# A change to a kernel

A Trainium2 kernel in Tile for eight cores. Each change is traced through the code before it is run; then its result is given, and at the end why.

## The inputs

From the reference program:

~~~python
kernel_name = 'mk_xattn_ffn_d1_seqx_r8_deec02'
~~~

The reference program's inputs, by name, type and shape, before any split over the cores:

~~~text
x: bfloat16 [16, 64, 256]
ctx_512: bfloat16 [16, 64, 64]
L0_xattn_Wq: bfloat16 [2048, 256]
L0_xattn_w_kc_q: bfloat16 [16, 128, 192]
L0_xattn_w_kc_kv: bfloat16 [16, 128, 64]
L0_xattn_W_qr: bfloat16 [16, 192, 64]
L0_xattn_W_kr: bfloat16 [16, 64, 64]
L0_xattn_Wo: bfloat16 [256, 2048]
L0_ffn_router_w: bfloat16 [16, 256]
L0_ffn_expert_bias: bfloat16 [16]
L0_ffn_gate_proj: bfloat16 [16, 256, 224]
L0_ffn_up_proj: bfloat16 [16, 256, 224]
L0_ffn_down_proj: bfloat16 [16, 224, 256]
~~~

## The kernel

This version passes the check below.

~~~python
import numpy as np
from concourse import mybir
BF = mybir.dt.bfloat16
HF = mybir.dt.float16
F32 = mybir.dt.float32
ACT = mybir.ActivationFunctionType
ALU = mybir.AluOpType
AX = mybir.AxisListType
ENG = mybir.EngineType
CORES = ("core_a", "core_b", "hbm")
E, I, H = 16, 224, 256
def input_shard_spec():
    return {
        "x": (CORES, None, None),
        "ctx_512": (CORES, None, None),
        "L0_xattn_Wq": (CORES, None),
        "L0_xattn_w_kc_q": (CORES, None, None),
        "L0_xattn_w_kc_kv": (CORES, None, None),
        "L0_xattn_W_qr": (CORES, None, None),
        "L0_xattn_W_kr": (CORES, None, None),
        "L0_xattn_Wo": (None, CORES),
        "L0_ffn_gate_proj": (CORES, None, None),
        "L0_ffn_up_proj": (CORES, None, None),
    }
def _tables():
    inv = 1.0 / 10000.0 ** (np.arange(0, 64, 2, dtype=np.float32) / 64)
    f = np.arange(64, dtype=np.float32)[:, None] * inv[None, :]
    sin = np.repeat(np.sin(f), 2, axis=-1)
    cos = np.repeat(np.cos(f), 2, axis=-1)
    sin_signed = np.concatenate([-sin[:, :32], sin[:, 32:]], axis=1)
    rope = np.concatenate([cos, sin_signed], axis=1).astype(np.float32)
    rope = np.concatenate([rope, rope], axis=0)
    return rope
def kernel(tc, ins, outs):
    nc = tc.nc
    out = outs[0]
    rope_np = _tables()
    rope_d = nc.inline_tensor(rope_np, name="rope_tab")
    groups = [list(range(8))]
    def after(later, earlier, reason):
        tc.add_manual_dep(
            later.ins, earlier.ins.name,
            mybir.DependencyInfo(mybir.DependencyClass.Sync, mybir.DependencyReason.DATA), reason=reason,
        )
    from contextlib import ExitStack
    with ExitStack() as st:
        sb = st.enter_context(tc.tile_pool(name="sb", bufs=1))
        pp = st.enter_context(tc.psum_pool(name="pp", bufs=1))
        def ps(shape, dt, bank, name):
            return pp.tile(shape, dt, name=name, tag=f"bank{bank}")
        wq = sb.tile([128, 2, 256], BF, name="wq")
        wkcq = sb.tile([128, 2, 192], BF, name="wkcq")
        wqr = sb.tile([96, 2, 128], BF, name="wqr")
        wkr = sb.tile([64, 2, 64], BF, name="wkr")
        wkv = sb.tile([128, 2, 64], BF, name="wkv")
        wo = sb.tile([128, 2, 256], BF, name="wo")
        x_sb = sb.tile([128, 257], BF, name="x_sb")
        kv = sb.tile([128, 2, 64], BF, name="kv")
        rope = sb.tile([128, 128], F32, name="rope")
        ident_t = sb.tile([128, 128], BF, name="ident_t")
        rw = sb.tile([16, 256], BF, name="rw")
        bias = sb.tile([1, 16], BF, name="bias")
        lgu = [sb.tile([128, 2, 2, I], BF, name=n) for n in ("lgate", "lup")]
        gu_all = [[sb.tile([128, 2, 8 * I], BF, name=f"{n}{e}") for e in range(2)] for n in ("gate_all", "up_all")]
        down = [sb.tile([128, 7, 256], BF, name=f"down{g}") for g in range(4)]
        ones_bd = sb.tile([128, 2], HF, name="ones_bd")
        ident = ident_t[:]
        ident_h = sb.tile([128, 128], HF, name="ident_h")
        identh = ident_h[:]
        m_mine = [sb.tile([128, 128], HF, name=f"m_mine{j}") for j in range(2)]
        v_mine = sb.tile([128, 257], HF, name="v_mine")
        m_all = [sb.tile([128, 8, 128], HF, name=f"m_all{j}") for j in range(2)]
        v_all = sb.tile([128, 8, 257], HF, name="v_all")
        o_mine = sb.tile([128, 256], BF, name="o_mine")
        o_all = sb.tile([128, 8, 256], BF, name="o_all")
        eps = sb.tile([128, 1], F32, name="eps")
        ones_row = sb.tile([1, 128], BF, name="ones_row")
        bd = [sb.tile([128, 128], HF, name=f"bd{b}") for b in range(2)]
        junk = sb.tile([128, 512], BF, name="junk")
        cen = sb.tile([128, 2, 257], BF, name="cen")
        avg = sb.tile([128, 128], BF, name="avg")
        one = sb.tile([1, 1], F32, name="one")
        st.enter_context(tc.manual_schedule(engines={ENG.PE, ENG.Activation, ENG.DVE, ENG.SP}))
        gp, upj, dn = ins["L0_ffn_gate_proj"], ins["L0_ffn_up_proj"], ins["L0_ffn_down_proj"]
        nc.sync.dma_start(wq[:], ins["L0_xattn_Wq"].rearrange("(h k) c -> k h c", h=2))
        nc.scalar.dma_start(wkcq[:], ins["L0_xattn_w_kc_q"].rearrange("h k q -> k h q"))
        nc.sync.dma_start(wqr[:], ins["L0_xattn_W_qr"].rearrange("h (p j) r -> p h (j r)", j=2))
        nc.sync.dma_start(wkr[:], ins["L0_xattn_W_kr"].rearrange("h d r -> d h r"))
        nc.scalar.preload_act_table_set("natural_log_exp_and_others")
        dview = dn.rearrange("(r e) (ii b) h -> e r ii (b h)", e=2, b=7)
        def load_down(g, dep=None, ks=range(4)):
            for k in ks:
                ld = nc.sync.dma_start(
                    down[g][32 * k:32 * k + 32].rearrange("p b h -> p (b h)"), dview[g // 2, 4 * (g % 2) + k])
                if dep is not None:
                    after(ld, dep, "in order of use")
        nc.sync.dma_start(x_sb[:, 0:256], ins["x"].rearrange("b s c -> (b s) c"))
        def load_experts(w):
            nc.sync.dma_start(
                lgu[w][:].rearrange("p e j i -> p e (j i)"), (gp, upj)[w].rearrange("e (p j) i -> p e (j i)", j=2))
        load_down(0, None, (0, 1))
        load_experts(1)
        for hh in range(2):
            nc.sync.dma_start(kv[hh * 64:(hh + 1) * 64, :, :], ins["ctx_512"].rearrange("b l d -> l b d"))
        nc.sync.dma_start(rope[:], rope_d[:, :])
        nc.sync.dma_start(wo[:], ins["L0_xattn_Wo"].rearrange("(j p) k -> p j k", p=128))
        nc.sync.dma_start(wkv[:], ins["L0_xattn_w_kc_kv"].rearrange("h k d -> k h d"))
        load_experts(0)
        nc.gpsimd.memset(ident, 0.0)
        nc.gpsimd.affine_select(
            out=ident, in_=ident, compare_op=ALU.not_equal, fill=1.0, base=0, pattern=[[-1, 128]], channel_multiplier=1)
        nc.gpsimd.tensor_copy(identh, ident)
        nc.gpsimd.memset(ones_bd[:], 0.0)
        for hh in range(2):
            nc.gpsimd.memset(ones_bd[64 * hh:64 * hh + 64, hh:hh + 1], 1.0)
        nc.vector.memset(junk[:], 0.0)
        nc.vector.memset(eps[:], 1e-5)
        nc.vector.memset(ones_row[:], 0.5)
        nc.vector.memset(x_sb[:, 256:257], 0.0)
        nc.vector.memset(avg[:], 1.0 / 256)
        nc.vector.memset(one[:], 1.0)
        for b in range(2):
            nc.gpsimd.memset(bd[b][:], 0.0)
        nc.gpsimd.memset(cen[:], -1.0 / 256)
        for j in range(2):
            nc.gpsimd.affine_select(
                out=cen[:, j, 128 * j:128 * j + 128], in_=cen[:, j, 128 * j:128 * j + 128], compare_op=ALU.not_equal,
                fill=255.0 / 256, base=0, pattern=[[-1, 128]], channel_multiplier=1)
        nc.gpsimd.memset(cen[:, :, 256:257], 1.0 / 256)
        def warm(n, name, bank=7):
            jp = ps([128, 512], F32, bank, name)
            for _ in range(n):
                nc.tensor.matmul(jp[:], junk[:, 0:128], junk[:], start=True, stop=True)
        warm(6, "warm0")
        def ln_rstd(mv, rstd):
            nc.scalar.activation(rstd[:], mv[:, 1:2], ACT.Ln, bias=eps[:], scale=1.0)
            nc.scalar.activation(rstd[:], rstd[:], ACT.Exp, scale=-0.5)
        def ln_stats(src, name, defer=False):
            stats = sb.tile([128, 6], F32, name=name + "_st")
            mv = sb.tile([128, 2], F32, name=name + "_mv")
            nc.vector.bn_stats(stats[:], src)
            nc.vector.bn_aggr(mv[:], stats[:])
            rstd = sb.tile([128, 1], F32, name=name + "_rs")
            if not defer:
                ln_rstd(mv, rstd)
            return mv, rstd
        def ln_apply(src, mv, rstd, name):
            xh = sb.tile([128, 256], HF, name=name + "_xh")
            nc.vector.tensor_scalar(xh[:], src, mv[:, 0:1], rstd[:], op0=ALU.subtract, op1=ALU.mult)
            return xh
        pt_sb = sb.tile([96, 2, 2, 256], HF, name="pt_sb")
        wkcq_v = wkcq[:].rearrange("k h (p j) -> k h j p", j=2)
        pts = [ps([96, 2, 256], F32, 1 + h, f"pt{h}") for h in range(2)]
        def p_mm(h):
            for j in range(2):
                nc.tensor.matmul(pts[h][:, j, :], wkcq_v[:, h, j, :], wq[:, h, :], start=True, stop=True)
        p_mm(0)
        wT_p = ps([128, 4, 96], BF, 0, "wT_p")
        for h in range(2):
            nc.tensor.transpose(wT_p[:, h, :], wqr[:, h, :], ident[0:96, 0:96])
        for h in range(2):
            for j in range(2):
                nc.tensor.transpose(wT_p[64 * j:64 * j + 64, 2 + h, 0:64], wkr[:, h, :], ident[0:64, 0:64])
        p_mm(1)
        wT_sb = sb.tile([128, 4, 96], BF, name="wT_sb")
        nc.vector.tensor_copy(wT_sb[:, 0:2, :], wT_p[:, 0:2, :])
        nc.vector.tensor_copy(wT_sb[:, 2:4, 0:64], wT_p[:, 2:4, 0:64])
        nc.scalar.copy(pt_sb[:, 0], pts[0][:])
        nc.scalar.copy(pt_sb[:, 1], pts[1][:])
        a_ps = [ps([96, 2, 64], F32, bk, f"a_ps{bk}") for bk in (3, 6)]
        a_sb = sb.tile([96, 2, 2, 64], HF, name="a_sb")
        for j in range(2):
            sl = slice(64 * j, 64 * j + 64)
            for h in range(2):
                nc.tensor.matmul(a_ps[j][:, h, :], wT_sb[sl, h, :], wT_sb[sl, 2 + h, 0:64], start=True, stop=True)
        warm(1, "warm2")
        for j in range(2):
            nc.vector.tensor_copy(a_sb[:, j], a_ps[j][:])
        mv1, rstd1 = ln_stats(x_sb[:, 0:256], "ln1", defer=True)
        mp = [ps([128, 128], F32, bk, f"mp{bk}") for bk in (4, 7)]
        for jc in range(2):
            for h in range(2):
                for j in range(2):
                    nc.tensor.matmul(
                        mp[jc][:, 64 * h:64 * h + 64], pt_sb[:, h, j, 128 * jc:128 * jc + 128], a_sb[:, j, h, :],
                        start=(j == 0), stop=(j == 1))
        nc.scalar.copy(m_mine[0][:], mp[0][:])
        ln_rstd(mv1, rstd1)
        m_ready = nc.vector.tensor_copy(m_mine[1][:], mp[1][:])
        woT = [ps([128, 257], F32, bk, f"woT{bk}") for bk in (5, 3)]
        for h in range(2):
            for j in range(2):
                nc.tensor.matmul(woT[h][:], wo[:, j, 128 * h:128 * h + 128], cen[:, j, :], start=(j == 0), stop=(j == 1))
        warm(1, "warm3")
        xh1 = ln_apply(x_sb[:, 0:256], mv1, rstd1, "ln1")
        woT_sb = sb.tile([128, 2, 257], HF, name="woT_sb")
        for h in range(2):
            nc.scalar.copy(woT_sb[:, h], woT[h][:])
        xc = sb.tile([128, 256], HF, name="xc")
        xTp = ps([128, 2, 128], HF, 0, "xTp")
        for j in range(2):
            nc.tensor.transpose(xTp[:, j, :], xh1[:, 128 * j:128 * j + 128], identh)
        xT = sb.tile([128, 2, 128], HF, name="xT")
        nc.scalar.copy(xT[:], xTp[:])
        vp = ps([128, 257], F32, 6, "vp")
        for h in range(2):
            nc.tensor.matmul(vp[64 * h:64 * h + 64, :], wkv[:, h, :], woT_sb[:, h, :], start=True, stop=True)
        nc.scalar.copy(v_mine[:], vp[:])
        rc = sb.tile([128, 2, 64], F32, name="rc")
        rs = sb.tile([128, 2, 64], F32, name="rs")
        cosb = rope[:, 0:64].unsqueeze(1).broadcast_to([128, 2, 64])
        nc.vector.tensor_tensor(rc[:], kv[:], cosb, op=ALU.mult)
        for half in range(2):
            sinb = rope[:, 64 + 32 * half:96 + 32 * half].unsqueeze(1).broadcast_to([128, 2, 32])
            nc.vector.tensor_tensor(
                rs[:, :, 32 * half:32 * half + 32], kv[:, :, 32 - 32 * half:64 - 32 * half], sinb, op=ALU.mult
            )
        for b in range(2):
            for hh in range(2):
                sl = slice(64 * hh, 64 * hh + 64)
                nc.vector.tensor_tensor(bd[b][sl, sl], rc[sl, b, :], rs[sl, b, :], op=ALU.add)
        nc.vector.tensor_scalar(xc[:], x_sb[:, 0:256], mv1[:, 0:1], None, op0=ALU.subtract)
        bdT = sb.tile([128, 2, 128], HF, name="bdT")
        ga = [[t[:].rearrange("p j (r i) -> p j r i", r=8) for t in ts] for ts in gu_all]
        with tc.collective(
            replica_groups=groups, shared_outs=[m_all[0][:], m_all[1][:], v_all[:]] + [t[:] for ts in gu_all for t in ts], sems=7) as cc:
            n0 = [cc.remote_dma_broadcast_einops(
                m_all[j][:], m_mine[j][:], remote_sem=cc.sems[6 * j], repeat="R p f -> S p R f") for j in range(2)]
            n1 = cc.remote_dma_broadcast_einops(v_all[:], v_mine[:], remote_sem=cc.sems[1], repeat="R p f -> S p R f")
            ng = {}
            for e in range(2):
                for w in (1, 0):
                    ng[w, e] = sum(cc.remote_dma_broadcast_einops(
                        ga[w][e][:, j], lgu[w][:, e, j, :], remote_sem=cc.sems[2 + 2 * e + w], repeat="R p f -> S p R f")
                        for j in range(2))
            sent = cc.last_trigger
            for j in range(2):
                cc.wait_inc(cc.sems[6 * j], n0[j], acquire=[m_all[j][:]])
            cc.wait_inc(cc.sems[1], n1, acquire=[v_all[:]])
            for e in range(2):
                for w in range(2):
                    cc.wait_inc(cc.sems[2 + 2 * e + w], ng[w, e], acquire=[gu_all[w][e][:]])
        load_down(0, m_ready, (2, 3))
        for ld in (
            nc.sync.dma_start(rw[:], ins["L0_ffn_router_w"][:, :]),
            nc.sync.dma_start(bias[:], ins["L0_ffn_expert_bias"].rearrange("(o e) -> o e", o=1)),
        ):
            after(ld, m_ready, "exchange first")
        tT = sb.tile([128, 8, 128], HF, name="tT")
        stb, spb = [1, 2, 6, 7], [4, 5, 3, 0]
        tps = [ps([128, 2, 128], F32, stb[c], f"tp{c}") for c in range(4)]
        for j in range(2):
            for c in range(4):
                for k in range(2):
                    nc.tensor.matmul(
                        tps[c][:, k, :], m_all[j][:, 2 * c + k, :], xT[:, j, :], start=(j == 0 and k == 0), stop=(j == 1 and k == 1))
            if j == 0:
                bp = ps([128, 2, 128], HF, 3, "bp")
                for b in range(2):
                    nc.tensor.transpose(bp[:, b, :], bd[b][:], identh)
                nc.scalar.copy(bdT[:], bp[:])
        for c in range(4):
            if c % 2 == 0:
                nc.vector.tensor_copy(tT[:, 2 * c:2 * c + 2, :], tps[c][:])
            else:
                nc.scalar.copy(tT[:, 2 * c:2 * c + 2, :], tps[c][:])
        nmax = sb.tile([128, 16], HF, name="nmax")
        eT = sb.tile([128, 8, 128], HF, name="eT")
        rinv = sb.tile([128, 16], HF, name="rinv")
        cx = sb.tile([128, 8, 128], F32, name="cx")
        cT = sb.tile([128, 8, 128], HF, name="cT")
        sps, sts, smc = [None] * 4, [None] * 4, [None] * 4
        def pr(c):
            return slice(2 * c, 2 * c + 2)
        def score(c):
            sps[c] = ps([128, 2, 128], F32, spb[c], f"sp{c}")
            for k in range(2):
                for b in range(2):
                    nc.tensor.matmul(
                        sps[c][64 * b:64 * b + 64, k, :], tT[:, 2 * c + k, 64 * b:64 * b + 64], bdT[:, b, :], start=True, stop=True)
        def rowmax(c):
            nc.vector.tensor_reduce(
                nmax[:, 4 * c:4 * c + 4], sps[c][:].rearrange("p k (h l) -> p (k h) l", h=2), axis=AX.X, op=ALU.max, negate=True)
        def score_t(c):
            sts[c] = ps([128, 2, 128], F32, stb[c], f"sT{c}")
            for b in range(2):
                for h in range(2):
                    sl = slice(64 * h, 64 * h + 64)
                    nc.tensor.matmul(
                        sts[c][sl, :, 64 * b:64 * b + 64], bdT[:, b, sl], tT[:, pr(c), 64 * b:64 * b + 64],
                        start=(b == 0), stop=False)
        def expo(c):
            for k in range(2):
                for h in range(2):
                    n = 4 * c + 2 * k + h
                    nc.tensor.matmul(
                        sts[c][64 * h:64 * h + 64, k, :], nmax[:, n:n + 1].broadcast_to([128, 64]), identh,
                        start=False, stop=(k == 1))
            return nc.scalar.activation(eT[:, pr(c), :], sts[c][:], ACT.Exp)
        def sums(q):
            t = ps([128, 8], F32, (2, 7)[q], f"sums{q}")
            for k in range(4):
                nc.tensor.matmul(t[:, 2 * k:2 * k + 2], eT[:, 4 * q + k, :], ones_bd[:], start=True, stop=True)
            with nc.allow_low_precision("fp16 softmax normalizer"):
                nc.vector.reciprocal(rinv[:, 8 * q:8 * q + 8], t[:])
        def ctx(c):
            smc[c] = ps([128, 2, 128], F32, spb[c], f"smc{c}")
            for b in range(2):
                nc.tensor.matmul(
                    smc[c][:, :, 64 * b:64 * b + 64], bd[b][:], eT[:, pr(c), 64 * b:64 * b + 64], start=True, stop=True)
            nc.scalar.copy(cx[:, pr(c), :], smc[c][:])
        rbs = [None] * 2
        def rbc(q):
            rbs[q] = ps([128, 4, 128], F32, (6, 2)[q], f"rb{q}")
            for k in range(4):
                for h in range(2):
                    n = 8 * q + 2 * k + h
                    nc.tensor.matmul(
                        rbs[q][64 * h:64 * h + 64, k, :], rinv[:, n:n + 1].broadcast_to([128, 64]), identh,
                        start=True, stop=True)
        def norm(c):
            return nc.vector.tensor_tensor(cT[:, pr(c), :], rbs[c // 2][:, 2 * (c % 2):2 * (c % 2) + 2], cx[:, pr(c), :], op=ALU.mult)
        def out_t(c):
            for j in range(2):
                for k in (2 * c, 2 * c + 1):
                    nc.tensor.matmul(
                        ypT[j][:], v_all[:, k, 0:256].rearrange("p (c j) -> p j c", j=2)[:, j, :], cT[:, k, :],
                        start=False, stop=(k == 7))
        for c in range(4):
            score(c)
            rowmax(c)
        for c in range(4):
            score_t(c)
            expo(c)
        sums(0)
        ctx(0)
        ctx(1)
        sums(1)
        rbc(0)
        norm(0)
        ctx(2)
        ctx(3)
        rbc(1)
        rwT = sb.tile([128, 2, 16], BF, name="rwT")
        rwp = ps([128, 2, 16], BF, 4, "rwp")
        for j in range(2):
            nc.tensor.transpose(rwp[:, j, :], rw[:].rearrange("e (p j) -> e j p", j=2)[:, j, :], ident[0:16, 0:16])
        nc.scalar.mul(rwT[:], rwp[:], 0.5)
        ypT = [ps([128, 128], F32, bk, f"ypT{bk}") for bk in (1, 7)]
        for j in range(2):
            nc.tensor.matmul(
                ypT[j][:], xc[:].rearrange("t (p j) -> t j p", j=2)[:, j, :], identh, start=True, stop=False)
        for c in range(4):
            if c:
                nm = norm(c)
            out_t(c)
        load_down(1, nm)
        units = [(g, bs) for g in range(4) for bs in (range(0, 4), range(4, 7))]
        banks = [(2, 4), (7, 5), (1, 0)]
        gu, sgs, sus, aws = {}, {}, {}, {}
        def gate_up(u, which=(0, 1)):
            g, bs = units[u]
            for s in which:
                t = ps([128, 4, 128], F32, banks[u % 3][s], f"gu{u}_{s}")
                wv = gu_all[s][g // 2][:, :, 4 * I * (g % 2):4 * I * (g % 2 + 1)].rearrange("p j (q b) -> p j q b", b=7)
                for n, b in enumerate(bs):
                    for j in range(2):
                        nc.tensor.matmul(t[:, n, :], wv[:, j, :, b], (x2T, x1cT)[s][:, j, :], start=(j == 0), stop=(j == 1))
                gu[u, s] = t
        def act_gu(u, silu=True, dve=True):
            n = len(units[u][1])
            if silu:
                sgs[u] = sb.tile([128, 4, 128], BF, name=f"sg{u}")
                nc.scalar.activation(sgs[u][:, 0:n], gu[u, 0][:, 0:n], ACT.Silu)
            if dve:
                sus[u] = sb.tile([128, 4, 128], BF, name=f"su{u}")
                nc.vector.tensor_tensor(sus[u][:, 0:n], gu[u, 1][:, 0:n], sgs[u][:, 0:n], op=ALU.mult)
        def act_w(u):
            n = len(units[u][1])
            aws[u] = sb.tile([128, 4, 128], BF, name=f"aw{u}")
            nc.vector.tensor_tensor(
                aws[u][:, 0:n], sus[u][:, 0:n], wB[:, units[u][0], :].unsqueeze(1).broadcast_to([128, n, 128]), op=ALU.mult)
        def down_mm(u):
            g, bs = units[u]
            for n, b in enumerate(bs):
                nc.tensor.matmul(op[:], aws[u][:, n, :], down[g][:, b, :], start=(u == 0 and n == 0), stop=(u == 7 and n == 2))
        warm(2, "warm4", 5)
        x1cT = sb.tile([128, 2, 128], BF, name="x1cT")
        sq = sb.tile([128, 2, 128], BF, name="sq")
        for j in range(2):
            nc.scalar.activation(sq[:, j, :], ypT[j][:], ACT.Square)
            nc.vector.tensor_copy(x1cT[:, 1 - j, :], ypT[1 - j][:])
        varB = ps([128, 128], F32, 3, "varB")
        for j in range(2):
            nc.tensor.matmul(varB[:], avg[:], sq[:, j, :], start=(j == 0), stop=(j == 1))
        rstdB = sb.tile([128, 128], F32, name="rstdB")
        nc.scalar.activation(rstdB[:], varB[:], ACT.Ln, bias=eps[:], scale=1.0)
        nc.scalar.activation(rstdB[:], rstdB[:], ACT.Exp, scale=-0.5)
        nc.scalar.preload_act_table_set("silu_and_others")
        x2T = sb.tile([128, 2, 128], HF, name="x2T")
        for j in range(2):
            x2w = nc.vector.tensor_tensor(x2T[:, j, :], ypT[j][:], rstdB[:], op=ALU.mult)
        for g in (2, 3):
            load_down(g, x2w)
        warm(1, "warm5", 5)
        for u in range(3):
            gate_up(u, which=(1,))
        lp = ps([128, 16], F32, 3, "lp")
        for j in range(2):
            nc.tensor.matmul(lp[:], x2T[:, j, :], rwT[:, j, :], start=(j == 0), stop=False)
        nc.tensor.matmul(lp[:], ones_row[:], bias[:], start=False, stop=True)
        top = sb.tile([128, 8], F32, name="top")
        nc.vector.max(top[:], lp[:])
        th = sb.tile([128, 16], F32, name="th")
        nc.scalar.activation(th[:], lp[:], ACT.Tanh, bias=top[:, 0:1], scale=-1.0)
        mask = sb.tile([128, 16], F32, name="mask")
        nc.vector.tensor_scalar(mask[:], lp[:], top[:, 3:4], None, op0=ALU.is_ge)
        den = sb.tile([128, 16], F32, name="den")
        num = sb.tile([128, 16], F32, name="num")
        nc.vector.tensor_scalar(den[:], th[:], 1.0, None, op0=ALU.add)
        nc.vector.scalar_tensor_tensor(num[:], th[:], 1.0, mask[:], op0=ALU.subtract, op1=ALU.mult)
        nc.vector.reciprocal(den[:], den[:])
        wt = sb.tile([128, 16], BF, name="wt")
        sm = sb.tile([128, 1], F32, name="sm")
        nc.vector.scalar_tensor_tensor(wt[:], num[:], -1.0, den[:], op0=ALU.mult, op1=ALU.mult, accum_out=sm[:])
        rsm = sb.tile([128, 1], F32, name="rsm")
        wB = sb.tile([128, 4, 128], BF, name="wB")
        for u in range(3):
            gate_up(u, which=(0,))
        act_gu(0)
        act_gu(1, dve=False)
        yp = ps([128, 257], F32, 6, "yp")
        nc.tensor.matmul(yp[:], ident, x_sb[:], start=True, stop=False)
        for k in range(8):
            nc.tensor.matmul(yp[:], cT[:, k, :], v_all[:, k, :], start=False, stop=(k == 7))
        rsr = ps([128, 1], F32, 3, "rsr")
        nc.tensor.matmul(rsr[:], rstdB[0:1, :], one[:], start=True, stop=True)
        rstd2 = sb.tile([128, 1], F32, name="rstd2")
        nc.vector.tensor_copy(rstd2[:], rsr[:])
        wps = ps([128, 4, 128], F32, 3, "wps")
        for g in range(4):
            for k in range(4):
                e = 2 * (4 * (g % 2) + k) + g // 2
                nc.tensor.matmul(
                    wps[32 * k:32 * k + 32, g, :], wt[:, e:e + 1].broadcast_to([128, 32]), ident, start=True, stop=True)
        nc.scalar.copy(wB[:], wps[:])
        act_gu(1, silu=False)
        x1 = sb.tile([128, 256], F32, name="x1")
        ybar = sb.tile([128, 1], F32, name="ybar")
        nc.scalar.copy(ybar[:], yp[:, 256:257])
        nc.scalar.activation(x1[:], yp[:, 0:256], ACT.Identity, bias=ybar[:])
        op = ps([128, 256], F32, 6, "op")
        for u in range(8):
            if u > 1:
                act_gu(u)
            act_w(u)
            if u == 0:
                nc.vector.reciprocal(rsm[:], sm[:])
                nc.vector.tensor_tensor(rsm[:], rsm[:], rstd2[:], op=ALU.mult)
            if u < 5:
                gate_up(u + 3, which=(1, 0))
            down_mm(u)
        nc.vector.scalar_tensor_tensor(o_mine[:], op[:], rsm[:], x1[:], op0=ALU.mult, op1=ALU.add)
        with tc.collective(replica_groups=groups, shared_outs=[o_all[:]], sems=1) as cc:
            (s2,) = cc.sems
            n2 = cc.remote_dma_broadcast_einops(o_all[:], o_mine[:], remote_sem=s2, repeat="R p f -> S p R f")
            cc.wait_inc(s2, n2, acquire=[o_all[:]])
        nc.sync.dma_start(out.rearrange("(r b) s c -> (b s) r c", r=8), o_all[:])
~~~

## The check

Each version is built for the chip and then run in the instruction-level simulator with its race detector on. The run must end, and the outputs must be finite and agree with the reference within bounds. A version can fail by a data race, a semaphore race, a deadlock, NaN or inf, wrong values, a read of memory that it has not written, or a refusal by the build. The simulator fills memory that was never written with NaN and refuses most reads of bytes that still belong to an earlier tile. Tile gives a tile its slot at its first write; tiles of one tag take their slots in the order in which the code first writes them, while other ready work may be reordered; a deadlock over slots is found when the kernel is built.

## Change 1, to the kernel above

~~~diff
--- before.py
+++ after.py
@@ -96,7 +96,7 @@
                     after(ld, dep, "in order of use")
         nc.sync.dma_start(x_sb[:, 0:256], ins["x"].rearrange("b s c -> (b s) c"))
         def load_experts(w):
-            nc.sync.dma_start(
+            return nc.sync.dma_start(
                 lgu[w][:].rearrange("p e j i -> p e (j i)"), (gp, upj)[w].rearrange("e (p j) i -> p e (j i)", j=2))
         load_down(0, None, (0, 1))
         load_experts(1)
@@ -105,7 +105,6 @@
         nc.sync.dma_start(rope[:], rope_d[:, :])
         nc.sync.dma_start(wo[:], ins["L0_xattn_Wo"].rearrange("(j p) k -> p j k", p=128))
         nc.sync.dma_start(wkv[:], ins["L0_xattn_w_kc_kv"].rearrange("h k d -> k h d"))
-        load_experts(0)
         nc.gpsimd.memset(ident, 0.0)
         nc.gpsimd.affine_select(
             out=ident, in_=ident, compare_op=ALU.not_equal, fill=1.0, base=0, pattern=[[-1, 128]], channel_multiplier=1)
@@ -146,8 +145,8 @@
             return mv, rstd
         def ln_apply(src, mv, rstd, name):
             xh = sb.tile([128, 256], HF, name=name + "_xh")
-            nc.vector.tensor_scalar(xh[:], src, mv[:, 0:1], rstd[:], op0=ALU.subtract, op1=ALU.mult)
-            return xh
+            ins_ = nc.vector.tensor_scalar(xh[:], src, mv[:, 0:1], rstd[:], op0=ALU.subtract, op1=ALU.mult)
+            return xh, ins_
         pt_sb = sb.tile([96, 2, 2, 256], HF, name="pt_sb")
         wkcq_v = wkcq[:].rearrange("k h (p j) -> k h j p", j=2)
         pts = [ps([96, 2, 256], F32, 1 + h, f"pt{h}") for h in range(2)]
@@ -192,7 +191,8 @@
             for j in range(2):
                 nc.tensor.matmul(woT[h][:], wo[:, j, 128 * h:128 * h + 128], cen[:, j, :], start=(j == 0), stop=(j == 1))
         warm(1, "warm3")
-        xh1 = ln_apply(x_sb[:, 0:256], mv1, rstd1, "ln1")
+        xh1, xh1w = ln_apply(x_sb[:, 0:256], mv1, rstd1, "ln1")
+        after(load_experts(0), xh1w, "exchange first")
         woT_sb = sb.tile([128, 2, 257], HF, name="woT_sb")
         for h in range(2):
             nc.scalar.copy(woT_sb[:, h], woT[h][:])
@@ -240,12 +240,12 @@
             for e in range(2):
                 for w in range(2):
                     cc.wait_inc(cc.sems[2 + 2 * e + w], ng[w, e], acquire=[gu_all[w][e][:]])
-        load_down(0, m_ready, (2, 3))
+        load_down(0, xh1w, (2, 3))
         for ld in (
             nc.sync.dma_start(rw[:], ins["L0_ffn_router_w"][:, :]),
             nc.sync.dma_start(bias[:], ins["L0_ffn_expert_bias"].rearrange("(o e) -> o e", o=1)),
         ):
-            after(ld, m_ready, "exchange first")
+            after(ld, xh1w, "exchange first")
         tT = sb.tile([128, 8, 128], HF, name="tT")
         stb, spb = [1, 2, 6, 7], [4, 5, 3, 0]
         tps = [ps([128, 2, 128], F32, stb[c], f"tp{c}") for c in range(4)]
@@ -298,11 +298,11 @@
                         start=False, stop=(k == 1))
             return nc.scalar.activation(eT[:, pr(c), :], sts[c][:], ACT.Exp)
         def sums(q):
-            t = ps([128, 8], F32, (2, 7)[q], f"sums{q}")
             for k in range(4):
-                nc.tensor.matmul(t[:, 2 * k:2 * k + 2], eT[:, 4 * q + k, :], ones_bd[:], start=True, stop=True)
+                n = 8 * q + 2 * k
+                nc.tensor.matmul(sm_p[:, n:n + 2], eT[:, 4 * q + k, :], ones_bd[:], start=True, stop=True)
             with nc.allow_low_precision("fp16 softmax normalizer"):
-                nc.vector.reciprocal(rinv[:, 8 * q:8 * q + 8], t[:])
+                nc.vector.reciprocal(rinv[:, 8 * q:8 * q + 8], sm_p[:, 8 * q:8 * q + 8])
         def ctx(c):
             smc[c] = ps([128, 2, 128], F32, spb[c], f"smc{c}")
             for b in range(2):
@@ -311,7 +311,7 @@
             nc.scalar.copy(cx[:, pr(c), :], smc[c][:])
         rbs = [None] * 2
         def rbc(q):
-            rbs[q] = ps([128, 4, 128], F32, (6, 2)[q], f"rb{q}")
+            rbs[q] = ps([128, 4, 128], F32, (7, 2)[q], f"rb{q}")
             for k in range(4):
                 for h in range(2):
                     n = 8 * q + 2 * k + h
@@ -332,29 +332,30 @@
         for c in range(4):
             score_t(c)
             expo(c)
+        sm_p = ps([128, 16], F32, 2, "sm_p")
         sums(0)
         ctx(0)
         ctx(1)
+        rwT = sb.tile([128, 2, 16], BF, name="rwT")
+        rwp = ps([128, 2, 16], BF, 7, "rwp")
+        for j in range(2):
+            nc.tensor.transpose(rwp[:, j, :], rw[:].rearrange("e (p j) -> e j p", j=2)[:, j, :], ident[0:16, 0:16])
+        ypT = [ps([128, 128], F32, bk, f"ypT{bk}") for bk in (1, 6)]
+        for j in range(2):
+            nc.tensor.matmul(
+                ypT[j][:], xc[:].rearrange("t (p j) -> t j p", j=2)[:, j, :], identh, start=True, stop=False)
         sums(1)
         rbc(0)
         norm(0)
         ctx(2)
         ctx(3)
         rbc(1)
-        rwT = sb.tile([128, 2, 16], BF, name="rwT")
-        rwp = ps([128, 2, 16], BF, 4, "rwp")
-        for j in range(2):
-            nc.tensor.transpose(rwp[:, j, :], rw[:].rearrange("e (p j) -> e j p", j=2)[:, j, :], ident[0:16, 0:16])
-        nc.scalar.mul(rwT[:], rwp[:], 0.5)
-        ypT = [ps([128, 128], F32, bk, f"ypT{bk}") for bk in (1, 7)]
-        for j in range(2):
-            nc.tensor.matmul(
-                ypT[j][:], xc[:].rearrange("t (p j) -> t j p", j=2)[:, j, :], identh, start=True, stop=False)
         for c in range(4):
             if c:
                 nm = norm(c)
             out_t(c)
         load_down(1, nm)
+        nc.scalar.mul(rwT[:], rwp[:], 0.5)
         units = [(g, bs) for g in range(4) for bs in (range(0, 4), range(4, 7))]
         banks = [(2, 4), (7, 5), (1, 0)]
         gu, sgs, sus, aws = {}, {}, {}, {}
@@ -385,11 +386,13 @@
             for n, b in enumerate(bs):
                 nc.tensor.matmul(op[:], aws[u][:, n, :], down[g][:, b, :], start=(u == 0 and n == 0), stop=(u == 7 and n == 2))
         warm(2, "warm4", 5)
+        x2T = sb.tile([128, 2, 128], HF, name="x2T")
         x1cT = sb.tile([128, 2, 128], BF, name="x1cT")
         sq = sb.tile([128, 2, 128], BF, name="sq")
-        for j in range(2):
-            nc.scalar.activation(sq[:, j, :], ypT[j][:], ACT.Square)
-            nc.vector.tensor_copy(x1cT[:, 1 - j, :], ypT[1 - j][:])
+        nc.vector.tensor_copy(x1cT[:, 0, :], ypT[0][:])
+        nc.scalar.copy(x1cT[:, 1, :], ypT[1][:])
+        nc.vector.tensor_tensor(sq[:], x1cT[:], x1cT[:], op=ALU.mult)
+        gate_up(0, which=(1,))
         varB = ps([128, 128], F32, 3, "varB")
         for j in range(2):
             nc.tensor.matmul(varB[:], avg[:], sq[:, j, :], start=(j == 0), stop=(j == 1))
@@ -397,13 +400,11 @@
         nc.scalar.activation(rstdB[:], varB[:], ACT.Ln, bias=eps[:], scale=1.0)
         nc.scalar.activation(rstdB[:], rstdB[:], ACT.Exp, scale=-0.5)
         nc.scalar.preload_act_table_set("silu_and_others")
-        x2T = sb.tile([128, 2, 128], HF, name="x2T")
         for j in range(2):
             x2w = nc.vector.tensor_tensor(x2T[:, j, :], ypT[j][:], rstdB[:], op=ALU.mult)
         for g in (2, 3):
             load_down(g, x2w)
-        warm(1, "warm5", 5)
-        for u in range(3):
+        for u in (1, 2):
             gate_up(u, which=(1,))
         lp = ps([128, 16], F32, 3, "lp")
         for j in range(2):
@@ -429,14 +430,6 @@
             gate_up(u, which=(0,))
         act_gu(0)
         act_gu(1, dve=False)
-        yp = ps([128, 257], F32, 6, "yp")
-        nc.tensor.matmul(yp[:], ident, x_sb[:], start=True, stop=False)
-        for k in range(8):
-            nc.tensor.matmul(yp[:], cT[:, k, :], v_all[:, k, :], start=False, stop=(k == 7))
-        rsr = ps([128, 1], F32, 3, "rsr")
-        nc.tensor.matmul(rsr[:], rstdB[0:1, :], one[:], start=True, stop=True)
-        rstd2 = sb.tile([128, 1], F32, name="rstd2")
-        nc.vector.tensor_copy(rstd2[:], rsr[:])
         wps = ps([128, 4, 128], F32, 3, "wps")
         for g in range(4):
             for k in range(4):
@@ -445,18 +438,23 @@
                     wps[32 * k:32 * k + 32, g, :], wt[:, e:e + 1].broadcast_to([128, 32]), ident, start=True, stop=True)
         nc.scalar.copy(wB[:], wps[:])
         act_gu(1, silu=False)
+        yp = ps([128, 258], F32, 6, "yp")
+        nc.tensor.matmul(yp[:, 0:257], ident, x_sb[:], start=True, stop=False)
+        nc.tensor.matmul(yp[:, 257:258], rstdB[0:1, :], one[:], start=True, stop=True)
+        for k in range(8):
+            nc.tensor.matmul(yp[:, 0:257], cT[:, k, :], v_all[:, k, :], start=False, stop=(k == 7))
         x1 = sb.tile([128, 256], F32, name="x1")
-        ybar = sb.tile([128, 1], F32, name="ybar")
-        nc.scalar.copy(ybar[:], yp[:, 256:257])
-        nc.scalar.activation(x1[:], yp[:, 0:256], ACT.Identity, bias=ybar[:])
-        op = ps([128, 256], F32, 6, "op")
+        ybar = sb.tile([128, 2], F32, name="ybar")
+        op = ps([128, 256], F32, 3, "op")
         for u in range(8):
             if u > 1:
                 act_gu(u)
             act_w(u)
-            if u == 0:
+            if u == 2:
+                nc.scalar.copy(ybar[:], yp[:, 256:258])
+                nc.scalar.activation(x1[:], yp[:, 0:256], ACT.Identity, bias=ybar[:, 0:1])
                 nc.vector.reciprocal(rsm[:], sm[:])
-                nc.vector.tensor_tensor(rsm[:], rsm[:], rstd2[:], op=ALU.mult)
+                nc.vector.tensor_tensor(rsm[:], rsm[:], ybar[:, 1:2], op=ALU.mult)
             if u < 5:
                 gate_up(u + 3, which=(1, 0))
             down_mm(u)
~~~

### Trace

1. Hunks, in order.
   - `load_experts` now returns its DMA. The `load_experts(0)` call leaves the head of the SP stream.
   - `ln_apply` also returns its instruction, and the one call unpacks two values. `load_experts(0)`, `load_down(0, …, (2, 3))` and the `rw`/`bias` loads now depend on `xh1w`.
   - `sums` writes slices of one tile `sm_p` ([128,16] F32, bank 2) instead of tiles on banks 2 and 7.
   - `rbc(0)` moves from bank 6 to bank 7.
   - `rwp` moves from bank 4 to bank 7, and its transposes move before `sums(1)`. `ypT` is on banks 1 and 6 and is opened earlier. `nc.scalar.mul(rwT[:], rwp[:], 0.5)` moves after `load_down(1, nm)`.
   - `sq` becomes a DVE product of `x1cT`. `gate_up(0, which=(1,))` moves ahead of `varB`, the `x2T` tile is declared earlier, and `warm5` goes.
   - `yp` becomes [128,258] and takes in the `rsr` column. It is read at `u == 2`. `op` moves to bank 3, and `ybar` becomes [128,2].

2. `load_experts(0)`: who reads `lgu[0]` before it is loaded? The readers are the broadcasts `lgu[w][:, e, j, :]` inside the first collective, which the code reaches after the new call. The load waits on `xh1w`, a DVE instruction needing `x_sb`, `mv1` and `rstd1`. None of these needs an SP load later than `load_experts(0)`, so no loop through SP. `m_ready` has other users? Its three `after` uses are all replaced, and the broadcast still depends on `m_mine[1]` through data.

3. `sm_p`, bank 2. Writers before it under this tag are `tp1` (stb[1]=2) and `sT1`. `tp1` is read by the `tT` copy and `sT1` by `expo(1)`, both written earlier. `sums(0)` writes columns 0..7 as four closed groups and `sums(1)` writes columns 8..15. Each has start=True, and each clears bits of the bank, but nothing later accumulates in those columns. Reads are `sm_p[:, 8 * q:8 * q + 8]`, exactly the columns written. The next tile on the tag is `rb1`, after the second reciprocal; on DVE that reciprocal precedes `norm(0)`. This tag's chain is sound.

4. Bank 6: `tp2`, `sT2`, `ypT1`, `yp`. `ypT1` opens after `expo(2)` has read `sT2`; that read is already written above it. Its group runs from `xc` to k=7 in `out_t(3)`. Bank 1: `sT0`, `ypT0`, then `gu2_0`. `ypT0` is last read by `x2w`, before `gate_up(2, which=(0,))`. Both tags are in order.

5. Bank 7, first trips: `tp3`, `sT3`, then `rwp`, then `rb0`, then `gu1_0`. `rwp` is first written by `nc.tensor.transpose(rwp[:, j, :], …)` after `ctx(1)`. `sT3` is released by `expo(3)`, so `rwp` gets the slot. `rb0` is `ps([128, 4, 128], F32, (7, 2)[q], f"rb{q}")` with q=0, so tag `bank7`. The pool has `bufs=1`, so `rb0`'s first write has to wait until every accessor of `rwp` is done.

6. Which accessors does `rwp` have? Two transposes on PE and `nc.scalar.mul(rwT[:], rwp[:], 0.5)` on ACT. The mul now stands after the loop `for c in range(4): … out_t(c)` and `load_down(1, nm)`. What stands before it on ACT, after `ctx(1)`? The copies `nc.scalar.copy(cx[:, pr(c), :], smc[c][:])` of `ctx(2)` and `ctx(3)`.

7. Are those copies able to run before `rbc(0)`? The code reads `sums(1)`, `rbc(0)`, `norm(0)`, `ctx(2)`, `ctx(3)`. On PE the matmuls of `ctx(2)` come after the eight of `rbc(0)`. So:
   - PE: `rbc(0)`'s first matmul waits for the bank 7 slot, held by `rwp`.
   - `rwp` is freed by the ACT `mul`.
   - ACT: `mul` sits behind the copy of `smc[2]`.
   - That copy waits for PE's `ctx(2)` matmuls, behind `rbc(0)`.
   The cycle is closed.

8. Could the scheduler lift the `mul` over the copies? It depends only on `rwp`, so data would permit it. The kernel enters `tc.manual_schedule(engines={ENG.PE, ENG.Activation, ENG.DVE, ENG.SP})`, naming both PE and Activation. Its body is not printed; from its name and arguments these queues keep the written order. The Trainium skill's PSUM page describes the ScalarE queue as strict FIFO, and MATMULs as starting and completing in program order, so no engine reorders its way out. Before the change, `rwp`'s reader stood directly after its transposes and no later bank 4 write came between; the old order had no such loop. Here the slot cycle stands.

9. The remaining places. `x1cT` is filled by one DVE copy (j=0) and one ACT copy (j=1), then `sq` reads both, each written first. `gate_up(0, which=(1,))` uses `x1cT` and bank 4, whose last tile is `smc0`, read by its copy long before. `x2T` is only named in the tuple there; index s=1 picks `x1cT`. Nothing unwritten is read.

10. `yp`, bank 6, by hand. `nc.tensor.matmul(yp[:, 0:257], ident, x_sb[:], start=True, stop=False)` writes x with bits set. Then `yp[:, 257:258]` is written with `start=True`. By the Trainium skill's PSUM page such a matmul clears the bits of the whole 2 KiB bank on the quadrants it writes; [128,258] F32 is 1032 bytes, one bank, all four quadrants. Next k=0 has `start=False` on cleared bits, so on a chip it overwrites columns 0..256 and x is lost; k=1..7 add. On a chip, `x1` would then hold the attention output without the residual. That is a second fault, if a run is ever reached. The value in column 257 survives, since later writes stay within 0:257.

11. Tail. `op` on bank 3 follows `varB`, `lp`, `wps`; `wps` is read by the `wB` copy before `down_mm(0)`. At `u == 2`, `ybar` is written from `yp[:, 256:258]` before `x1` and `rsm` use it, and `x1` before `o_mine`. The operands are in order there.

12. Weighing. The bank 7 cycle (`rwp` to `rb0`) holds whenever PE and ACT keep written order, and a cycle over slots is met at build, ahead of any number. If the `mul` were hoisted on ACT, the cleared bits in `yp` would then be the fault that remains. The forecast is a deadlock found by the build.

Verdict before the run: it deadlocks (chance of passing: 3 in 100).

### Result

The version deadlocked.

~~~text
concourse.bass_interp.DeadlockException: Deadlock detected!
Tile rb0_421 (needed by I-422, InstMatmult from kernel.py::318) is waiting for a slot of tag 'bank7' of pool 'pp' (bufs=1); all of that tag's slots are held by rwp_409.
If the tiles on a line above must be live at the same time, raise bufs= for their tag or give some of them another tag.
Core 0, ins I-423, InstMatmult from kernel.py::318 deadlocked waiting for instruction I-422, InstMatmult from kernel.py::318 to start in instruction I-423
Core 0, ins I-424, InstMatmult from kernel.py::318 deadlocked waiting for instruction I-422, InstMatmult from kernel.py::318 to start in instruction I-424
Core 0, ins I-426, InstMatmult from kernel.py::318 deadlocked waiting for instruction I-423, InstMatmult from kernels/tile_own_5
~~~

## Trying a fix

Steps 5 to 7 found it: `rb0_421`, needed by I-422, waits for `bank7`, held by `rwp_409` until the late `mul`. I-423 and I-424 queue behind I-422; the I-426 line is cut. `rwp` needs a bank whose next tile follows `mul`: bank 4. Step 10's `yp` clearing is mended too.

~~~diff
--- before.py
+++ after.py
@@ -338,5 +338,5 @@
         ctx(1)
         rwT = sb.tile([128, 2, 16], BF, name="rwT")
-        rwp = ps([128, 2, 16], BF, 7, "rwp")
+        rwp = ps([128, 2, 16], BF, 4, "rwp")
         for j in range(2):
             nc.tensor.transpose(rwp[:, j, :], rw[:].rearrange("e (p j) -> e j p", j=2)[:, j, :], ident[0:16, 0:16])
@@ -440,6 +440,6 @@
         act_gu(1, silu=False)
         yp = ps([128, 258], F32, 6, "yp")
+        nc.tensor.matmul(yp[:, 257:258], rstdB[0:1, :], one[:], start=True, stop=True)
         nc.tensor.matmul(yp[:, 0:257], ident, x_sb[:], start=True, stop=False)
-        nc.tensor.matmul(yp[:, 257:258], rstdB[0:1, :], one[:], start=True, stop=True)
         for k in range(8):
             nc.tensor.matmul(yp[:, 0:257], cT[:, k, :], v_all[:, k, :], start=False, stop=(k == 7))
~~~

Bank 4 now runs `smc0`, `rwp`, `gu0_1`. The copy of `smc0` precedes `rwp`, and `mul` precedes the `x1cT` copy that `gate_up(0)` needs anyway, so no loop forms. Bank 7 passes from `sT3` to `rb0`. In `yp`, column 257 is closed before the residual opens its group; clearing bits keeps its data. The risk left is the bf16 squares in `sq` or an unseen ordering fault; both look small. Chance of passing: 88 in 100.

The patched version passed the check.

The run confirms that the slot cycle is gone and that the outputs agree with the reference; the patched version was not run on a chip. The patch cures the fault for the check. It gives up `rwp` on bank 7, and its transposes now wait for the copy of `smc[0]`. By the same order, the `mul` placed straight after the transposes should also open the cycle. The swap in `yp` was not tested alone, so neither its need nor its effect is proven.

## Why change 1 failed

The deciding rule is that a tag's one slot passes on only after its holder's last accessor; it comes from the code's `bufs=1` and the message. Before the change, `rwp` was on bank 4 and its `mul` stood directly after the transposes, ahead of anything that needed the tag's next tile, `gu0_1`.

On a chip. The build stops while the instructions are being ordered, so no program exists and nothing reaches a chip.

The trace in hindsight. The forecast was right, by the right cause: steps 6 and 7 close the cycle. Two details of steps 2 to 5 are wrong, and neither touches the cycle. Step 2 counts three `after` uses of `m_ready`, but the code passes it in two places, `load_down(0, m_ready, (2, 3))` and the `rw`/`bias` loop, which make four dependencies; all of them are replaced. The lists of earlier tiles in steps 3 to 5 are incomplete: `pt1` was on bank 2 before `tp1`, `pt0` and `tp0` on bank 1 before `sT0`, `a_ps6` and `vp` on bank 6, and the first tiles of bank 7 were `warm` tiles and `mp7`, not `tp3`.

Step 8 took the meaning of `tc.manual_schedule`, whose body is not printed, from its name; the message is consistent with that reading.

Step 10's second fault rests on the Trainium skill's PSUM page: the `start=True` write of `yp[:, 257:258]` clears the whole bank's bits after x was written, so on a chip k=0 would overwrite x. The failing run never got there, so no run shows it. The patched version does not have it: it writes column 257 first, then `yp[:, 0:257]` with `start=True`.

To carry over. When a tile moves to another tag, its last accessor moves later, or the tile that takes its slot is written earlier, check that the last accessor does not wait, through data or through the kept order of an engine, for work that needs the tile that takes its slot or for anything queued behind that work.
